# Two-layer decoder forward pass with attention, selective scan and quantized feed-forward blocks

A Trainium2 kernel in Tile, and a series of changes to it. Each change is traced through the code, then its result is given.

The kernel runs four batches of 512 tokens by 512 features through two decoder layers: linear attention, a selective scan, a ternary feed-forward block, grouped attention, cross-attention and a table-coded feed-forward block. Most matmuls on the Tensor engine take operands split into a high and a low part, accumulate in PSUM tiles of the pools `psa` and `psm`, and are evacuated by the Scalar and Vector engines. Weights, keys, values and row statistics are staged in DRAM tiles and loaded back into rotating tags of the SBUF pool `sb`, while constants stay in pool `c`. Generators such as `stage_A` and `stage_F1`, and the queues `mp` and `fillers`, interleave the stages in the order in which the code is written. Tile tracks the reads and writes of every tile, places the semaphores and hands a slot on when all accessors of its earlier tile are done.

## The inputs

The reference program's inputs, by name, type and shape:

~~~text
x: float32 [4, 512, 512]
ctx_1024: float32 [4, 512, 256]
L0_attn_q_w: float32 [512, 512]
L0_attn_q_b: float32 [512]
L0_attn_k_w: float32 [512, 512]
L0_attn_k_b: float32 [512]
L0_attn_v_w: float32 [512, 512]
L0_attn_v_b: float32 [512]
L0_attn_o_w: float32 [512, 512]
L0_attn_o_b: float32 [512]
L0_xattn_in_proj_w: float32 [512, 256]
L0_xattn_conv_w: float32 [512, 1, 4]
L0_xattn_conv_b: float32 [512]
L0_xattn_x_proj_w: float32 [48, 512]
L0_xattn_dt_proj_w: float32 [512, 16]
L0_xattn_dt_proj_b: float32 [512]
L0_xattn_A_log: float32 [512, 16]
L0_xattn_D: float32 [512]
L0_ffn_w_fc: float32 [1280, 512]
L0_ffn_w_proj: float32 [512, 1280]
L1_attn_weight_qkv: float32 [768, 512]
L1_attn_weight_proj: float32 [512, 512]
L1_xattn_Wq: float32 [512, 2048]
L1_xattn_Wk: float32 [256, 2048]
L1_xattn_Wv: float32 [256, 2048]
L1_xattn_Wo: float32 [2048, 512]
L1_xattn_gq: float32 [128]
L1_xattn_gk: float32 [128]
L1_ffn_lut: float32 [16]
L1_ffn_gate_idx: int32 [1376, 512]
L1_ffn_up_idx: int32 [1376, 512]
L1_ffn_down_idx: int32 [512, 1376]
~~~

## The kernel

This version passes the check below.

~~~python
from collections import deque
from contextlib import ExitStack
import numpy as np
import concourse.bass as bass
import concourse.tile as tile
from concourse import mybir
from concourse.masks import make_identity
from concourse._compat import with_exitstack
F32 = mybir.dt.float32
F32R = mybir.dt.float32r
I32 = mybir.dt.int32
AF = mybir.ActivationFunctionType
ALU = mybir.AluOpType
AX = mybir.AxisListType
NB = 4
T = 512
D = 512
SP_QUADS = (
    (-2.321687378756357, 0.43240706918640565),
    (-1.4247363777333693, 2.702104908211726),
    (-0.0822521082478041, 3.2574703000495675),
    (1.0093577039499766, 1.1060629067889431),
)
SP_LEAD = 0.005232681294100975
MAGIC = 1597463040.0
SQ128 = 11.313708498984761
@with_exitstack
def decoder_kernel(ctx: ExitStack, tc: tile.TileContext, a: dict, out: bass.AP):
    nc = tc.nc
    V, S, G, PE, DM = nc.vector, nc.scalar, nc.gpsimd, nc.tensor, nc.sync
    def pool(name, bufs, **kw):
        return ctx.enter_context(tc.tile_pool(name=name, bufs=bufs, **kw))
    cpool = pool("c", 1)
    psa = pool("psa", 1, space=bass.MemoryType.PSUM)
    psm = pool("psm", 4, space=bass.MemoryType.PSUM)
    dram = pool("dr", 1, space=bass.MemoryType.DRAM)
    sb = pool("sb", 2)
    def mm_ps():
        return psm.tile([128, 512], F32, tag="mm", name="mmps")
    def tile2(tag, bufs, dt=F32, shape=(128, 512)):
        return sb.tile(list(shape), dt, tag=tag, name=tag, bufs=bufs)
    def tmp():
        return tile2("tmp", 5)
    ident = cpool.tile([128, 128], F32, name="ident")
    make_identity(nc, ident[:])
    ones32 = cpool.tile([128, 32], F32, name="ones32")
    V.memset(ones32[:], 1.0 / 128)
    onesN = cpool.tile([128, 128], F32, name="onesN")
    V.memset(onesN[:], 1.0)
    ones2 = cpool.tile([128, 128], F32R, name="ones2")
    V.tensor_copy(ones2[:], onesN[:])
    mask32 = cpool.tile([128, 128], F32, name="mask32")
    V.memset(mask32[:], 0.0)
    mask4 = cpool.tile([128, 4], F32, name="mask4")
    V.memset(mask4[:], 0.0)
    for j in range(4):
        V.memset(mask32[32 * j:32 * j + 32, 32 * j:32 * j + 32], 1.0)
        V.memset(mask4[32 * j:32 * j + 32, j:j + 1], 1.0)
    def cload(name, shape):
        t = cpool.tile(list(shape), F32, name="c_" + name)
        DM.dma_start(t[:], a[name])
        return t
    conv_w = cload("conv_w", (128, 4, 4))
    conv_b = cload("conv_b", (128, 4))
    dtb = cload("dt_b", (128, 4))
    Dp = cload("Dp", (128, 4))
    V.tensor_scalar(Dp[:], Dp[:], 0.5, None, ALU.mult)
    Aneg = cload("A_log", (128, 64))
    S.activation(Aneg[:], Aneg[:], AF.Exp)
    V.tensor_scalar(Aneg[:], Aneg[:], -1.0, None, ALU.mult)
    xpw = cload("x_projT", (128, 4, 128))
    bq = cload("q_b", (128, 4))
    xsc = cpool.tile([128, 1], F32, name="xsc")
    V.memset(xsc[:], 0.5)
    V.tensor_reduce(xsc[0:32, :], ident[0:32, 16:32], AX.X, ALU.add)
    V.tensor_scalar(xsc[0:32, :], xsc[0:32, :], -0.25, 0.5, ALU.mult, ALU.add)
    nbq = cpool.tile([128, 4], F32, name="nbq")
    V.tensor_scalar(nbq[:], bq[:], -1.0, None, ALU.mult)
    spc = cpool.tile([128, 4], F32, name="spc")
    for i, (qa, _) in enumerate(SP_QUADS):
        V.memset(spc[:, i:i + 1], qa)
    browt = cpool.tile([66, 512], F32R, name="browt")
    dtw = cload("dt_projT", (128, 128))
    brow = {}
    dA = []
    NDA = 2
    for i in range(NDA):
        t = cpool.tile([128, 2, 512], F32, name=f"dA{i}")
        G.memset(t[:, :, 0:1], 0.0)
        dA.append(t)
    dA_i = [0]
    gqk = cpool.tile([128, 1], F32, name="gqk")
    nguard = cpool.tile([128, 1], F32, name="nguard")
    lutb = cpool.tile([128, 16], F32, name="lutb")
    lutd = cpool.tile([128, 8], F32, name="lutd")
    def consts_brow():
        for bi, nm in enumerate(("k_b", "v_b", "o_b")):
            p0 = 32 * bi
            r0 = tmp()
            hi, lo = tile2("hh", 3, F32R), tile2("hl", 3, F32R)
            DM.dma_start(r0[0:1, :], a[nm])
            V.tensor_copy(hi[0:1, :], r0[0:1, :])
            V.tensor_tensor(lo[0:1, :], r0[0:1, :], hi[0:1, :], ALU.subtract)
            DM.dma_start(browt[p0:p0 + 1, :].bitcast(F32), hi[0:1, :].bitcast(F32))
            DM.dma_start(browt[p0 + 1:p0 + 2, :].bitcast(F32), lo[0:1, :].bitcast(F32))
            brow[nm] = (ones2[p0:p0 + 2, :], browt[p0:p0 + 2, :])
    def consts_late():
        gq = cload("gq", (128, 1))
        gk = cload("gk", (128, 1))
        V.tensor_tensor(gqk[:], gq[:], gk[:], ALU.mult)
        DM.dma_start(lutb[:], a["lut"].broadcast_to([128, 16]))
        lv = lutb[:].rearrange("p (j two) -> p j two", two=2)
        V.tensor_tensor(lutd[:], lv[:, :, 1], lv[:, :, 0], ALU.subtract)
        grow = tmp()
        DM.dma_start(grow[:, 0:128], a["gq_row"].broadcast_to([128, 128]))
        DM.dma_start(grow[:, 128:256], a["gk_row"].broadcast_to([128, 128]))
        V.tensor_tensor(grow[:, 0:128], grow[:, 0:128], grow[:, 128:256], ALU.mult)
        V.scalar_tensor_tensor(grow[:, 128:256], grow[:, 0:128], -1.0, grow[:, 0:128], ALU.mult, ALU.max)
        V.tensor_reduce(nguard[:], grow[:, 128:256], AX.X, ALU.max)
        V.tensor_scalar(nguard[:], nguard[:], -SQ128, 60.0, ALU.mult, ALU.add)
        V.tensor_scalar(nguard[:], nguard[:], 0.0, None, ALU.min)
    def dscr(name, shape, dt=F32):
        return dram.tile(list(shape), dt, name="d_" + name, tag="d_" + name)
    NCH = dict(q_w=4, k_w=4, v_w=4, o_w=4, in_w=2, wq_a=4, wkv_a=2, wp_a=4,
               Wq=16, Wk=8, Wv=8, Wo=16, gate=10, up=10, down=10)
    wsc = {k: [dscr(f"{k}{c}", (128, 2, 512)) for c in range(n)] for k, n in NCH.items()}
    wsc["gateL"] = [dscr("gateL", (128, 2, 384))]
    wsc["upL"] = [dscr("upL", (128, 2, 384))]
    wsc["downL"] = [dscr("downL", (96, 2, 512))]
    wsc["fc"] = [dscr(f"fc{c}", (128, 512)) for c in range(10)]
    wsc["pj"] = [dscr(f"pj{c}", (128, 512)) for c in range(10)]
    wsc["ctx"] = [dscr(f"ctx{c}", (128, 2, 512)) for c in range(8)]
    x1_d = [[dscr(f"x1_{b}_{k}", (128, 512)) for k in range(4)] for b in range(NB)]
    xs_d = [[dscr(f"xs_{b}_{k}", (128, 512)) for k in range(4)] for b in range(NB)]
    xo_d = [[dscr(f"xo_{b}_{k}", (128, 512)) for k in range(4)] for b in range(NB)]
    bc_d = [dscr(f"bc{b}", (32, 512)) for b in range(NB)]
    K_d = [[dscr(f"K{b}_{h}", (128, 2, 512)) for h in range(16)] for b in range(NB)]
    V_d = [[[dscr(f"V{b}_{g}_{k}", (128, 4, 129)) for k in range(4)] for g in range(4)] for b in range(NB)]
    sk_d = [[dscr(f"sk{b}_{g}", (4, 512)) for g in range(4)] for b in range(NB)]
    sq_d = [[dscr(f"sq{b}_{g}", (4, 512)) for g in range(4)] for b in range(NB)]
    rq_d = [[dscr(f"rq{b}_{g}", (4, 512)) for g in range(4)] for b in range(NB)]
    kv_d = [[dscr(f"kv{b}_{k}", (128, 256)) for k in range(4)] for b in range(NB)]
    def split_raw(src, hi, lo, p=128):
        raw = tile2("xe", 2)
        DM.dma_start(raw[:p], src)
        S.copy(hi, raw[:p])
        G.tensor_tensor(lo, raw[:p], hi, ALU.subtract)
    have = set()
    def wload(name, c, p=128, w=512, keep=True):
        t = sb.tile([128, 2, w], F32R, tag="wst", name="wst", bufs=6)
        if (name, c) in have or name in ("gate", "up", "down", "gateL", "upL", "downL"):
            DM.dma_start(t[:p].bitcast(F32), wsc[name][c])
        else:
            split_raw(a[name][c], t[:p, 0, :], t[:p, 1, :], p)
            if keep:
                G.dma_start(wsc[name][c], t[:p].bitcast(F32))
                have.add((name, c))
        return t
    tern = {}
    def tern_stats(name):
        acc = cpool.tile([128, 10], F32, name="ta_" + name)
        for c in range(10):
            raw = tile2("rb", 2)
            DM.dma_start(raw[:], a[name][c])
            S.activation(raw[:], raw[:], AF.Abs, accum_out=acc[:, c:c + 1])
        s1 = cpool.tile([128, 1], F32, name="ts_" + name)
        V.tensor_reduce(s1[:], acc[:], AX.X, ALU.add)
        ps = mm_ps()
        PE.matmul(ps[:, 0:1], onesN[:], s1[:], start=True, stop=True)
        m = cpool.tile([128, 3], F32, name="tm_" + name)
        V.tensor_scalar(m[:, 0:1], ps[:, 0:1], 1.0 / 655360.0, 1e-5, ALU.mult, ALU.max)
        V.tensor_scalar(m[:, 1:2], m[:, 0:1], 0.7, None, ALU.mult)
        V.tensor_scalar(m[:, 2:3], m[:, 1:2], -1.0, None, ALU.mult)
        tern[name] = m
    def tern_scale():
        s = cpool.tile([128, 1], F32, name="tsc")
        mf, mp = tern["fc"], tern["pj"]
        V.tensor_tensor(s[:], mf[:, 0:1], mf[:, 0:1], ALU.mult)
        V.tensor_tensor(s[:], s[:], mp[:, 0:1], ALU.mult)
        tern["all"] = s
    def tern_prep(name):
        m = tern[name]
        for c in range(10):
            for o in (0, 256):
                q = sb.tile([128, 256], F32, tag="l_leaf", name="l_leaf", bufs=4)
                lt = sb.tile([128, 256], F32, tag="l_bit", name="l_bit", bufs=4)
                raw = q[:]
                DM.dma_start(raw, a[name][c][:, o:o + 256])
                V.tensor_scalar(lt[:], raw, m[:, 2:3], None, ALU.is_lt)
                V.scalar_tensor_tensor(q[:], raw, m[:, 1:2], lt[:], ALU.is_gt, ALU.subtract)
                G.dma_start(wsc[name][c][:, o:o + 256], q[:])
    def tern_load(name, c):
        q = tile2("pt", 4, F32R)
        DM.dma_start(q[:].bitcast(F32), wsc[name][c])
        return q
    def prep_lut(name, c, p=128, w=512):
        hw = w // 2
        for o in (0, hw):
            bits = []
            for k in range(4):
                bits.append(sb.tile([128, 256], I32, tag="l_bit", name="l_bit", bufs=4))
            idx = bits[3]
            DM.dma_start(idx[:p, :hw], a[name][c][:, o:o + hw])
            for k in range(4):
                V.tensor_scalar(bits[k][:p, :hw], idx[:p, :hw], 1 << k, None, ALU.bitwise_and)
            st = []
            for j in range(8):
                t = sb.tile([128, 256], F32, tag="l_leaf", name="l_leaf", bufs=4)
                if j % 2 == 0:
                    S.activation(t[:p, :hw], bits[0][:p, :hw], AF.Identity,
                                 scale=lutd[:p, j:j + 1], bias=lutb[:p, 2 * j:2 * j + 1])
                else:
                    G.tensor_scalar(t[:p, :hw], bits[0][:p, :hw], lutd[:p, j:j + 1],
                                    lutb[:p, 2 * j:2 * j + 1], ALU.mult, ALU.add)
                cur = (t, 0)
                while st and st[-1][1] == cur[1]:
                    lo_t, lev = st.pop()
                    V.copy_predicated(lo_t[:p, :hw], bits[lev + 1][:p, :hw], cur[0][:p, :hw])
                    cur = (lo_t, lev + 1)
                st.append(cur)
            w_t = st[0][0]
            hl = sb.tile([128, 2, 256], F32R, tag="l_hl", name="l_hl", bufs=1)
            S.copy(hl[:p, 0, :hw], w_t[:p, :hw])
            G.tensor_tensor(hl[:p, 1, :hw], w_t[:p, :hw], hl[:p, 0, :hw], ALU.subtract)
            G.dma_start(wsc[name][c][:, :, o:o + hw], hl[:p, :, :hw].bitcast(F32))
    def mm3(ps, lh, ll, rh, rl, start, stop):
        PE.matmul(ps, lh, rh, start=start, stop=False)
        PE.matmul(ps, lh, rl, start=False, stop=False)
        PE.matmul(ps, ll, rh, start=False, stop=stop)
    def rsqrt(src, w, eps, post=None):
        m = sb.tile([128, 16], F32, tag="rs_m", name="rs_m", bufs=3)
        hv = sb.tile([128, 16], F32, tag="rs_h", name="rs_h", bufs=3)
        y = sb.tile([128, 16], F32, tag="rs_y", name="rs_y", bufs=4)
        t = sb.tile([128, 16], F32, tag="rs_t", name="rs_t", bufs=3)
        it = sb.tile([128, 16], I32, tag="rs_i", name="rs_i", bufs=3)
        V.tensor_scalar(m[:, :w], src, eps, None, ALU.add)
        V.tensor_scalar(hv[:, :w], m[:, :w], -0.5, None, ALU.mult)
        V.tensor_scalar(it[:, :w], m[:, :w].bitcast(I32), 1, None, ALU.logical_shift_right)
        V.tensor_scalar(y[:, :w].bitcast(I32), it[:, :w], -1.0, MAGIC, ALU.mult, ALU.add)
        for i in range(3):
            V.tensor_tensor(t[:, :w], y[:, :w], y[:, :w], ALU.mult)
            V.tensor_tensor(t[:, :w], t[:, :w], hv[:, :w], ALU.mult)
            V.scalar_tensor_tensor(y[:, :w], t[:, :w], 1.5, y[:, :w], ALU.add, ALU.mult)
        if post is not None:
            V.tensor_scalar(y[:, :w], y[:, :w], post, None, ALU.mult)
        return y
    def ln_stats(mv, k, x):
        st = sb.tile([128, 6], F32, tag="bst", name="bst", bufs=4)
        V.bn_stats(st[:], x)
        V.bn_aggr(mv[:, k, :], st[:])
    def new_mv():
        return sb.tile([128, 4, 2], F32, tag="mv", name="mv", bufs=3)
    def ln_apply(x, mv, k, r, eng):
        if eng is V:
            V.tensor_scalar(x, x, mv[:, k, 0:1], r[:, k:k + 1], ALU.subtract, ALU.mult)
        else:
            nm = sb.tile([128, 1], F32, tag="nm", name="nm", bufs=4)
            V.scalar_tensor_tensor(nm[:], mv[:, k, 0:1], -1.0, r[:, k:k + 1], ALU.mult, ALU.mult)
            if eng is S:
                S.activation(x, x, AF.Identity, scale=r[:, k:k + 1], bias=nm[:])
            else:
                G.tensor_scalar(x, x, r[:, k:k + 1], nm[:], ALU.mult, ALU.add)
    def layernorm(xr, engs=(None, None, None, None)):
        mv = new_mv()
        for tb in range(4):
            ln_stats(mv, tb, xr[:, tb, :])
        r = rsqrt(mv[:, :, 1], 4, 1e-5)
        for tb in range(4):
            ln_apply(xr[:, tb, :], mv, tb, r, engs[tb] or V)
    def ln1(x):
        mv = new_mv()
        ln_stats(mv, 0, x)
        r = rsqrt(mv[:, 0:1, 1], 1, 1e-5)
        ln_apply(x, mv, 0, r, V)
    def new_xT():
        h = sb.tile([128, 4, 512], F32R, tag="xTh", name="xTh", bufs=1)
        l = sb.tile([128, 4, 512], F32R, tag="xTl", name="xTl", bufs=1)
        return h, l
    def transpose_split(src, h, l):
        ps = mm_ps()
        for fb in range(4):
            PE.transpose(ps[:, fb * 128:(fb + 1) * 128], src[:, fb * 128:(fb + 1) * 128], ident[:])
        pv = ps[:].rearrange("p (f t) -> p f t", f=4)
        S.copy(h, pv)
        V.tensor_tensor(l, pv, h, ALU.subtract)
    def to_xT(src):
        h, l = new_xT()
        for tb in range(4):
            ts = slice(tb * 128, tb * 128 + 128)
            transpose_split(src(tb), h[:, :, ts], l[:, :, ts])
        return h, l
    def accs():
        return [psa.tile([128, 512], F32, tag=f"acc{i}", name=f"acc{i}") for i in range(4)]
    fillers = deque()
    def fill(n=1):
        for _ in range(n):
            if fillers:
                fillers.popleft()()
    ow = []
    def load_ow():
        for kb in range(4):
            if kb < 2:
                t = tile2("kt", 2, F32R, (128, 2, 512))
                hi, lo = t[:, 0, :], t[:, 1, :]
            else:
                hi, lo = tile2("qh", 2, F32R)[:], tile2("ql", 2, F32R)[:]
            split_raw(a["o_w"][kb], hi, lo)
            ow.append((hi, lo))
    def stage_A(b):
        h, l = new_xT()
        for kb in range(4):
            raw = tmp()
            DM.dma_start(raw[:], a["xT"][b, kb])
            S.copy(h[:, kb, :], raw[:])
            G.tensor_tensor(l[:, kb, :], raw[:], h[:, kb, :], ALU.subtract)
        qp = []
        for ob in range(4):
            w = wload("q_w", ob)
            ps = mm_ps()
            for kb in range(4):
                ks = slice(kb * 128, kb * 128 + 128)
                mm3(ps[:], w[:, 0, ks], w[:, 1, ks], h[:, kb, :], l[:, kb, :], kb == 0, kb == 3)
            t, e = tile2("qg", 6), tmp()
            S.activation(e[:], ps[:], AF.Relu, scale=-1.0, bias=nbq[:, ob:ob + 1])
            S.activation(e[:], e[:], AF.Exp, scale=-1.0)
            S.activation(t[:], ps[:], AF.Relu, bias=bq[:, ob:ob + 1])
            G.tensor_tensor(t[:], t[:], e[:], ALU.add)
            qp.append(t)
            yield
        kw = [wload("k_w", kb) for kb in range(4)]
        kp = []
        for tb in range(4):
            ts = slice(tb * 128, tb * 128 + 128)
            ps = mm_ps()
            PE.matmul(ps[:], *brow["k_b"], start=True, stop=False)
            for kb in range(4):
                mm3(ps[:], h[:, kb, ts], l[:, kb, ts], kw[kb][:, 0, :], kw[kb][:, 1, :], False, kb == 3)
            t, e = tile2("pt", 4), tmp()
            S.activation(e[:], ps[:], AF.Relu, scale=-1.0)
            S.activation(e[:], e[:], AF.Exp, scale=-1.0)
            V.scalar_tensor_tensor(t[:], ps[:], 0.0, e[:], ALU.max, ALU.add)
            kp.append(t)
            yield
        vw = [wload("v_w", kb) for kb in range(4)]
        vv = []
        for tb in range(4):
            ts = slice(tb * 128, tb * 128 + 128)
            ps = mm_ps()
            PE.matmul(ps[:], *brow["v_b"], start=True, stop=False)
            for kb in range(4):
                mm3(ps[:], h[:, kb, ts], l[:, kb, ts], vw[kb][:, 0, :], vw[kb][:, 1, :], False, kb == 3)
            t = tile2("sq", 4, shape=(128, 4, 129))
            S.copy(t[:, :, 0:128], ps[:].rearrange("p (g e) -> p g e", g=4))
            G.memset(t[:, :, 128:129], 1.0)
            vv.append(t)
            yield
        kvt = tile2("vh", 2, shape=(128, 4, 132))
        kvm = [kvt[:, g, :] for g in range(4)]
        for g in range(4):
            ps = mm_ps()
            gs = slice(g * 128, g * 128 + 128)
            for tb in range(4):
                PE.matmul(ps[:, 0:129], kp[tb][:, gs], vv[tb][:, g, :], start=tb == 0, stop=tb == 3)
            t = kvm[g]
            V.tensor_tensor(t[:, 0:128], ps[:, 0:128], mask32[:], ALU.mult)
            V.tensor_scalar(t[:, 128:132], mask4[:], ps[:, 128:129], None, ALU.mult)
        yield
        prev = None
        for tb in range(5):
            nxt = None
            if tb < 4:
                ts = slice(tb * 128, tb * 128 + 128)
                at = tmp()
                for hf in range(2):
                    ps = mm_ps()
                    for g2 in range(2):
                        g = 2 * hf + g2
                        PE.matmul(ps[:, g2 * 132:g2 * 132 + 132], qp[g][:, ts], kvm[g], start=True, stop=True)
                    pv = ps[:, 0:264].rearrange("p (g e) -> p g e", g=2)
                    rz = sb.tile([128, 2, 4], F32, tag="A_rz", name="A_rz", bufs=4)
                    V.tensor_scalar(rz[:], pv[:, :, 128:132], 1e-6, None, ALU.add)
                    V.reciprocal(rz[:], rz[:])
                    V.tensor_tensor(
                        at[:, hf * 256:hf * 256 + 256].rearrange("p (g h d) -> p g h d", g=2, h=4),
                        pv[:, :, 0:128].rearrange("p g (h d) -> p g h d", h=4),
                        rz[:].unsqueeze(3).broadcast_to([128, 2, 4, 32]), ALU.mult)
                nxt = (tb, at)
            if prev is not None:
                ptb, pat = prev
                ah, al = tile2("hh", 3, F32R, (128, 4, 128)), tile2("hl", 3, F32R, (128, 4, 128))
                transpose_split(pat[:], ah[:], al[:])
                xt = tile2("on", 2)
                DM.dma_start(xt[:], a["x_tok"][b][:, ptb, :])
                ps = mm_ps()
                PE.matmul(ps[:], *brow["o_b"], start=True, stop=False)
                for kb in range(4):
                    mm3(ps[:], ah[:, kb, :], al[:, kb, :], ow[kb][0], ow[kb][1], False, kb == 3)
                V.tensor_tensor(xt[:], ps[:], xt[:], ALU.add)
                ln1(xt[:])
                DM.dma_start(x1_d[b][ptb], xt[:])
            prev = nxt
            yield
    mst = {}
    def units_MP(b):
        st = {}
        def start():
            st["u"] = sb.tile([128, 4, 512], F32, tag="M_u", name="M_u", bufs=1)
            st["dt"] = sb.tile([128, 4, 512], F32, tag="M_dt", name="M_dt", bufs=1)
            st["v"] = sb.tile([128, 4, 512], F32, tag="M_v", name="M_v", bufs=1)
            mst[b] = st
        def conv(d2):
            if d2 == 0:
                start()
            u = st["u"]
            ct = [wload("ctx", 2 * b + kb) for kb in range(2)]
            w = [wload("in_w", kb) for kb in range(2)]
            for db in (2 * d2, 2 * d2 + 1):
                dsl = slice(db * 128, db * 128 + 128)
                ps = mm_ps()
                for kb in range(2):
                    mm3(ps[:], w[kb][:, 0, dsl], w[kb][:, 1, dsl], ct[kb][:, 0, :], ct[kb][:, 1, :],
                        kb == 0, kb == 1)
                pad = tile2("rms", 1, shape=(128, 516))
                G.memset(pad[:, 0:3], 0.0)
                S.copy(pad[:, 3:515], ps[:])
                c = tmp()
                V.tensor_scalar(c[:], pad[:, 0:512], conv_w[:, db, 0:1], conv_b[:, db:db + 1], ALU.mult, ALU.add)
                for j in range(1, 4):
                    V.scalar_tensor_tensor(c[:], pad[:, j:j + 512], conv_w[:, db, j:j + 1], c[:], ALU.mult, ALU.add)
                th = tmp()
                S.activation(th[:], c[:], AF.Tanh, scale=0.5)
                V.scalar_tensor_tensor(u[:, db, :], th[:], 1.0, c[:], ALU.add, ALU.mult)
        def xproj():
            u = st["u"]
            ps = mm_ps()
            for db in range(4):
                PE.matmul(ps[:], xpw[:, db, :], u[:, db, :], start=db == 0, stop=db == 3)
            xd = tile2("M_xd", 1)
            S.activation(xd[:], ps[:], AF.Identity, scale=xsc[:])
            DM.dma_start(bc_d[b][0:16, :], xd[16:32, :])
            DM.dma_start(bc_d[b][16:32, :], xd[48:64, :])
            st["xd"] = xd
        def dtp(db):
            u, dt, v, xd = st["u"], st["dt"], st["v"], st["xd"]
            dsl = slice(db * 128, db * 128 + 128)
            ps = mm_ps()
            rs = slice(32 * db, 32 * db + 16)
            PE.matmul(ps[:], dtw[rs, :], xd[rs, :], start=True, stop=True)
            e, acc = tmp(), tmp()
            S.activation(e[:], ps[:], AF.Abs, bias=dtb[:, db:db + 1])
            S.activation(e[:], e[:], AF.Exp, scale=-1.0)
            V.tensor_scalar(dt[:, db, :], ps[:], dtb[:, db:db + 1], 0.0, ALU.add, ALU.max)
            for i, (_, qb) in enumerate(SP_QUADS):
                q = tmp()
                S.activation(q[:], e[:], AF.Square, bias=spc[:, i:i + 1])
                V.scalar_tensor_tensor(acc[:], q[:], qb, e[:] if i == 0 else acc[:], ALU.add, ALU.mult)
            V.scalar_tensor_tensor(dt[:, db, :], acc[:], SP_LEAD, dt[:, db, :], ALU.mult, ALU.add)
            G.tensor_tensor(v[:, db, :], u[:, db, :], dt[:, db, :], ALU.mult)
            G.tensor_scalar(u[:, db, :], u[:, db, :], Dp[:, db:db + 1], 0.0, ALU.mult, ALU.add)
        return [lambda: conv(0), lambda: conv(1), xproj] + [lambda db=db: dtp(db) for db in range(4)]
    def stage_M(b):
        y, dt, v = mst[b]["u"], mst[b]["dt"], mst[b]["v"]
        for n2 in range(8):
            Bt = sb.tile([128, 2, 512], F32, tag="M_BC", name="M_BC", bufs=3)
            Ct = sb.tile([128, 2, 512], F32, tag="M_BC", name="M_BC", bufs=3)
            DM.dma_start(Bt[:], bc_d[b][2 * n2:2 * n2 + 2, :].rearrange("(o n) t -> o n t", o=1).broadcast_to([128, 2, 512]))
            DM.dma_start(Ct[:], bc_d[b][16 + 2 * n2:18 + 2 * n2, :].rearrange("(o n) t -> o n t", o=1).broadcast_to([128, 2, 512]))
            for db in range(4):
                da = dA[dA_i[0] % NDA]
                dA_i[0] += 1
                for j in range(2):
                    n = 2 * n2 + j
                    S.activation(da[:, j, 1:512], dt[:, db, 1:512], AF.Exp, scale=Aneg[:, db * 16 + n:db * 16 + n + 1])
                s = sb.tile([128, 2, 512], F32, tag="M_s", name="M_s", bufs=2)
                V.tensor_tensor(s[:], v[:, db:db + 1, :].broadcast_to([128, 2, 512]), Bt[:], ALU.mult)
                sf = s[:].rearrange("p n t -> p (n t)")
                V.tensor_tensor_scan(sf, da[:].rearrange("p n t -> p (n t)"), sf, 0.0, ALU.mult, ALU.add)
                V.tensor_tensor(s[:], s[:], Ct[:], ALU.mult)
                G.tensor_tensor(y[:, db, :], s[:, 0, :], y[:, db, :], ALU.add)
                G.tensor_tensor(y[:, db, :], s[:, 1, :], y[:, db, :], ALU.add)
    def stage_G(b):
        y = mst[b]["u"]
        xr = sb.tile([128, 4, 512], F32, tag="xr", name="xr", bufs=1)
        for k in range(4):
            DM.dma_start(xr[:, k, :], x1_d[b][k])
        for db in range(4):
            sg = tmp()
            S.activation(sg[:], xr[:, db, :], AF.Tanh, scale=0.5)
            V.scalar_tensor_tensor(sg[:], sg[:], 1.0, xr[:, db, :], ALU.add, ALU.mult)
            V.scalar_tensor_tensor(y[:, db, :], sg[:], 0.5, y[:, db, :], ALU.mult, ALU.mult)
        for lb in range(4):
            ps = mm_ps()
            for db in range(4):
                PE.transpose(ps[:, db * 128:db * 128 + 128], y[:, db, lb * 128:lb * 128 + 128], ident[:])
            V.tensor_tensor(xr[:, lb, :], ps[:], xr[:, lb, :], ALU.add)
        layernorm(xr, (V, S, V, G))
        return xr
    def stage_F0(xr, side):
        h, l = to_xT(lambda tb: xr[:, tb, :])
        acc = accs()
        prev = None
        for c in range(11):
            nxt = None
            if c < 10:
                w = tern_load("fc", c)
                ps = mm_ps()
                for kb in range(4):
                    ks = slice(kb * 128, kb * 128 + 128)
                    PE.matmul(ps[:], w[:, ks], h[:, kb, :], start=kb == 0, stop=False)
                    PE.matmul(ps[:], w[:, ks], l[:, kb, :], start=False, stop=kb == 3)
                r = tmp()
                S.activation(r[:], ps[:], AF.Relu)
                hh, hl = tile2("hh", 3, F32R), tile2("hl", 3, F32R)
                S.activation(hh[:], r[:], AF.Square)
                V.scalar_tensor_tensor(r[:], ps[:], 0.0, r[:], ALU.max, ALU.mult)
                V.tensor_tensor(hl[:], r[:], hh[:], ALU.subtract)
                nxt = (hh, hl, tern_load("pj", c))
            if prev is not None:
                hh, hl, wp = prev
                for tb in range(4):
                    ts = slice(tb * 128, tb * 128 + 128)
                    PE.matmul(acc[tb][:], hh[:, ts], wp[:], start=c == 1, stop=False)
                    PE.matmul(acc[tb][:], hl[:, ts], wp[:], start=False, stop=c == 10)
            prev = nxt
            if side and c >= 2:
                side.popleft()()
        while side:
            side.popleft()()
        for tb in range(4):
            V.scalar_tensor_tensor(xr[:, tb, :], acc[tb][:], tern["all"][:], xr[:, tb, :], ALU.mult, ALU.add)
        layernorm(xr, (V, S, V, G))
    def stage_L1A_qkv(b, xr):
        h, l = to_xT(lambda tb: xr[:, tb, :])
        wq = [wload("wq_a", kb) for kb in range(4)]
        wkv = [wload("wkv_a", c) for c in range(2)]
        qs = []
        for tb in range(4):
            ts = slice(tb * 128, tb * 128 + 128)
            psq = mm_ps()
            for kb in range(4):
                mm3(psq[:], h[:, kb, ts], l[:, kb, ts], wq[kb][:, 0, :], wq[kb][:, 1, :], kb == 0, kb == 3)
            psk = mm_ps()
            for kb in range(4):
                c, o = kb // 2, (kb % 2) * 256
                mm3(psk[:, 0:256], h[:, kb, ts], l[:, kb, ts], wkv[c][:, 0, o:o + 256], wkv[c][:, 1, o:o + 256],
                    kb == 0, kb == 3)
            q = tile2("pt", 4)
            S.copy(q[:], psq[:])
            qs.append(q)
            t = tile2("sq", 4, shape=(128, 256))
            S.copy(t[:], psk[:, 0:256])
            S.dma_start(kv_d[b][tb], t[:])
        return qs
    def stage_L1A_att(b, tb, q):
        n = b + 1
        kvt = tile2("kt", 2, shape=(128, 4, 256))
        kvs = []
        for j in range(n):
            DM.dma_start(kvt[:, j, :], kv_d[j][tb])
            kvs.append(kvt[:, j, :])
        sc = sb.tile([128, 4, 16], F32, tag="L_sc", name="L_sc", bufs=2)
        q4 = q[:].rearrange("p (k r d) -> p k r d", k=4, r=4)
        for j in range(n):
            pr = tile2("qh", 2)
            kj = kvs[j][:, 0:128].rearrange("p (k d) -> p k d", k=4).unsqueeze(2).broadcast_to([128, 4, 4, 32])
            V.tensor_tensor(pr[:].rearrange("p (k r d) -> p k r d", k=4, r=4), q4, kj, ALU.mult)
            V.tensor_reduce(sc[:, j, :], pr[:].rearrange("p (h d) -> p h d", h=16), AX.X, ALU.add)
        mx = sb.tile([128, 16], F32, tag="L_mx", name="L_mx", bufs=2)
        if n == 1:
            V.tensor_copy(mx[:], sc[:, 0, :])
        else:
            V.tensor_tensor(mx[:], sc[:, 0, :], sc[:, 1, :], ALU.max)
            for j in range(2, n):
                V.tensor_tensor(mx[:], mx[:], sc[:, j, :], ALU.max)
        V.tensor_tensor(sc[:, :n, :], sc[:, :n, :], mx[:].unsqueeze(1).broadcast_to([128, n, 16]), ALU.subtract)
        S.activation(sc[:, :n, :], sc[:, :n, :], AF.Exp, scale=float(1.0 / np.sqrt(32.0)))
        sm = sb.tile([128, 16], F32, tag="L_sm", name="L_sm", bufs=2)
        if n == 1:
            V.tensor_copy(sm[:], sc[:, 0, :])
        else:
            V.tensor_tensor(sm[:], sc[:, 0, :], sc[:, 1, :], ALU.add)
            for j in range(2, n):
                V.tensor_tensor(sm[:], sm[:], sc[:, j, :], ALU.add)
        V.reciprocal(sm[:], sm[:])
        V.tensor_tensor(sc[:, :n, :], sc[:, :n, :], sm[:].unsqueeze(1).broadcast_to([128, n, 16]), ALU.mult)
        o = tile2("on", 2)
        for j in range(n):
            dst = o if j == 0 else tile2("qh", 2)
            pj = sc[:, j, :].rearrange("p (k r) -> p k r", k=4).unsqueeze(3).broadcast_to([128, 4, 4, 32])
            vj = kvs[j][:, 128:256].rearrange("p (k d) -> p k d", k=4).unsqueeze(2).broadcast_to([128, 4, 4, 32])
            V.tensor_tensor(dst[:].rearrange("p (k r d) -> p k r d", k=4, r=4), pj, vj, ALU.mult)
            if j > 0:
                G.tensor_tensor(o[:], dst[:], o[:], ALU.add)
        return o
    def stage_L1A_out(b, tbs, os_, xr):
        ohl = []
        for o in os_:
            oh, ol = tile2("hh", 3, F32R, (128, 4, 128)), tile2("hl", 3, F32R, (128, 4, 128))
            transpose_split(o[:], oh[:], ol[:])
            ohl.append((oh, ol))
        wp = [wload("wp_a", kb) for kb in range(4)]
        for tb, (oh, ol) in zip(tbs, ohl):
            ps = mm_ps()
            for kb in range(4):
                mm3(ps[:], oh[:, kb, :], ol[:, kb, :], wp[kb][:, 0, :], wp[kb][:, 1, :], kb == 0, kb == 3)
            V.tensor_tensor(xr[:, tb, :], ps[:], xr[:, tb, :], ALU.add)
    def rms_rows(sqs, dst):
        ps = mm_ps()
        for j in range(4):
            PE.matmul(ps[32 * j:32 * j + 32, :], ones32[:], sqs[j][:], start=True, stop=True)
        t = tile2("rms", 1)
        S.copy(t[:], ps[:])
        S.dma_start(dst, t[0:128:32, :])
    def unit_KV(b, g):
        ct = [wload("ctx", 2 * b + kb) for kb in range(2)]
        wk = [wload("Wk", 2 * g + kb) for kb in range(2)]
        sqs = []
        for hd in range(4):
            hs = slice(hd * 128, hd * 128 + 128)
            ps = mm_ps()
            for kb in range(2):
                mm3(ps[:], wk[kb][:, 0, hs], wk[kb][:, 1, hs], ct[kb][:, 0, :], ct[kb][:, 1, :], kb == 0, kb == 1)
            sq = tile2("sq", 4)
            S.activation(sq[:], ps[:], AF.Square)
            sqs.append(sq)
            kt = tile2("kt", 2, F32R, (128, 2, 512))
            S.copy(kt[:, 0, :], ps[:])
            V.tensor_tensor(kt[:, 1, :], ps[:], kt[:, 0, :], ALU.subtract)
            DM.dma_start(K_d[b][4 * g + hd], kt[:].bitcast(F32))
        wv = [wload("Wv", 2 * g + kb) for kb in range(2)]
        for kvb in range(4):
            ks = slice(kvb * 128, kvb * 128 + 128)
            ps = mm_ps()
            for kb in range(2):
                mm3(ps[:], ct[kb][:, 0, ks], ct[kb][:, 1, ks], wv[kb][:, 0, :], wv[kb][:, 1, :], kb == 0, kb == 1)
            t = tile2("vh", 2, shape=(128, 4, 132))[:, :, 0:129]
            S.copy(t[:, :, 0:128], ps[:].rearrange("p (g e) -> p g e", g=4))
            G.memset(t[:, :, 128:129], 1.0)
            S.dma_start(V_d[b][g][kvb], t[:])
            if kvb == 0:
                rms_rows(sqs, sk_d[b][g])
    def units_KV(b):
        return [lambda g=g: unit_KV(b, g) for g in range(4)]
    LOOK = 6
    def stage_X(b, xr, hook=None):
        for k in range(4):
            DM.dma_start(xs_d[b][k], xr[:, k, :])
        h, l = to_xT(lambda tb: xr[:, tb, :])
        acc = accs()
        qg, rks, sqs, qn = {}, {}, {}, {}
        def proj(i):
            g, hd = i // 4, i % 4
            ps = mm_ps()
            w = wload("Wq", i)
            for kb in range(4):
                ks = slice(kb * 128, kb * 128 + 128)
                mm3(ps[:], w[:, 0, ks], w[:, 1, ks], h[:, kb, :], l[:, kb, :], kb == 0, kb == 3)
            sq = tile2("sq", 4)
            S.activation(sq[:], ps[:], AF.Square)
            sqs[i] = sq
            t = tile2("qg", 6)
            S.activation(t[:], ps[:], AF.Identity, scale=gqk[:])
            qg[i] = t
            if hd == 3:
                rms_rows([sqs[4 * g + j] for j in range(4)], sq_d[b][g])
                cq = sb.tile([128, 16], F32, tag="cq", name="cq", bufs=2)
                DM.dma_start(cq[:], sq_d[b][g][:].rearrange("h (p c) -> (h p) c", c=16))
                r = rsqrt(cq[:], 16, 1e-5)
                DM.dma_start(rq_d[b][g][:].rearrange("h (p c) -> (h p) c", c=16), r[:])
                ck = sb.tile([128, 16], F32, tag="ck", name="ck", bufs=2)
                DM.dma_start(ck[:], sk_d[b][g][:].rearrange("h (k p) -> p (h k)", p=128))
                rk = sb.tile([128, 16], F32, tag="rk", name="rk", bufs=3)
                V.tensor_copy(rk[:], rsqrt(ck[:], 16, 1e-5, post=1.0 / SQ128)[:])
                rks[g] = rk
        def norm(i):
            g, hd = i // 4, i % 4
            rb = tile2("rb", 2)
            DM.dma_start(rb[:], rq_d[b][g][hd:hd + 1, :].broadcast_to([128, 512]))
            t = qg.pop(i)
            V.tensor_tensor(t[:], t[:], rb[:], ALU.mult)
            qh, ql = tile2("qh", 2, F32R), tile2("ql", 2, F32R)
            S.copy(qh[:], t[:])
            G.tensor_tensor(ql[:], t[:], qh[:], ALU.subtract)
            qn[i] = (qh, ql)
        def score(i):
            g, hd = i // 4, i % 4
            kt = tile2("kt", 2, F32R, (128, 2, 512))
            DM.dma_start(kt[:].bitcast(F32), K_d[b][i])
            qh, ql = qn.pop(i)
            pt = []
            for kvb in range(4):
                ks = slice(kvb * 128, kvb * 128 + 128)
                ps = mm_ps()
                mm3(ps[:], kt[:, 0, ks], kt[:, 1, ks], qh[:], ql[:], True, True)
                p = tile2("pt", 4)
                S.activation(p[:], ps[:], AF.Exp, scale=rks[g][:, 4 * hd + kvb:4 * hd + kvb + 1], bias=nguard[:])
                pt.append(p)
            return pt
        def pv(i, pt):
            g, hd = i // 4, i % 4
            vt = tile2("vh", 2, shape=(128, 4, 132))[:, :, 0:129]
            for k in range(4):
                DM.dma_start(vt[:, k, :], V_d[b][g][k][:, hd, :])
            on = tile2("on", 2)
            for q2 in range(2):
                ps = mm_ps()
                for j in range(2):
                    qs = slice((2 * q2 + j) * 128, (2 * q2 + j) * 128 + 128)
                    for kvb in range(4):
                        PE.matmul(ps[:, j * 129:j * 129 + 129], pt[kvb][:, qs], vt[:, kvb, :],
                                  start=kvb == 0, stop=kvb == 3)
                pv_ = ps[:, 0:258].rearrange("p (i e) -> p i e", i=2)
                rz = sb.tile([128, 2, 1], F32, tag="X_rz", name="X_rz", bufs=4)
                V.reciprocal(rz[:], pv_[:, :, 128:129])
                V.tensor_tensor(on[:, q2 * 256:q2 * 256 + 256].rearrange("p (i e) -> p i e", i=2),
                                pv_[:, :, 0:128], rz[:].broadcast_to([128, 2, 128]), ALU.mult)
            return on
        def trn(on):
            oh, ol = tile2("hh", 3, F32R, (128, 4, 128)), tile2("hl", 3, F32R, (128, 4, 128))
            transpose_split(on[:], oh[:], ol[:])
            return oh, ol
        def wo(i, o2):
            oh, ol = o2
            w = wload("Wo", i)
            for tb in range(4):
                mm3(acc[tb][:], oh[:, tb, :], ol[:, tb, :], w[:, 0, :], w[:, 1, :], i == 0, i == 15)
        for i in range(4):
            proj(i)
        if b > 1:
            fill(1)
        for i in range(4, LOOK):
            proj(i)
        norm(0)
        on = None
        for i in range(16):
            pt = score(i)
            o2 = trn(on) if i else None
            if i + LOOK < 16:
                proj(i + LOOK)
            if i + 1 < 16:
                norm(i + 1)
            if hook is not None and i == 11:
                hook()
            if i:
                wo(i - 1, o2)
            on = pv(i, pt)
        wo(15, trn(on))
        return acc
    def stage_X_end(b, acc):
        for tb in range(4):
            t = tile2("xe", 2)
            DM.dma_start(t[:], xs_d[b][tb])
            V.tensor_tensor(t[:], acc[tb][:], t[:], ALU.add)
            ln1(t[:])
            DM.dma_start(xo_d[b][tb], t[:])
    def stage_F1(b):
        def get(tb):
            t = tile2("xe", 2)
            DM.dma_start(t[:], xo_d[b][tb])
            return t[:]
        h, l = to_xT(get)
        yield
        acc = accs()
        prev = None
        for c in range(12):
            nxt = None
            if c < 11:
                last = c == 10
                m = 96 if last else 128
                sfx, cc = ("L", 0) if last else ("", c)
                pss = []
                for nm in ("gate", "up"):
                    w = wload(nm + sfx, cc, w=4 * m)
                    ps = mm_ps()
                    for kb in range(4):
                        ks = slice(kb * m, kb * m + m)
                        mm3(ps[:m, :], w[:, 0, ks], w[:, 1, ks], h[:, kb, :], l[:, kb, :], kb == 0, kb == 3)
                    pss.append(ps)
                s = tmp()
                S.activation(s[:m, :], pss[0][:m, :], AF.Tanh, scale=0.5)
                V.scalar_tensor_tensor(s[:m, :], s[:m, :], 1.0, pss[0][:m, :], ALU.add, ALU.mult)
                V.tensor_tensor(s[:m, :], s[:m, :], pss[1][:m, :], ALU.mult)
                hh, hl = tile2("hh", 3, F32R), tile2("hl", 3, F32R)
                S.copy(hh[:m, :], s[:m, :])
                V.tensor_tensor(hl[:m, :], s[:m, :], hh[:m, :], ALU.subtract)
                nxt = (hh, hl, wload("down" + sfx, cc, p=m), m)
            if prev is not None:
                hh, hl, wd, m = prev
                for tb in range(4):
                    ts = slice(tb * 128, tb * 128 + 128)
                    mm3(acc[tb][:], hh[:m, ts], hl[:m, ts], wd[:m, 0, :], wd[:m, 1, :], c == 1, c == 11)
            prev = nxt
            yield
        if b == NB - 1:
            xr = sb.tile([128, 4, 512], F32, tag="xr", name="xr", bufs=1)
            for tb in range(4):
                DM.dma_start(xr[:, tb, :], xo_d[b][tb])
            for tb in range(4):
                V.scalar_tensor_tensor(xr[:, tb, :], acc[tb][:], 0.5, xr[:, tb, :], ALU.mult, ALU.add)
            layernorm(xr, (V, S, G, V))
            ts_ = [xr[:, tb, :] for tb in range(4)]
        for tb in range(4):
            if b < NB - 1:
                t = tile2("xe", 2)
                DM.dma_start(t[:], xo_d[b][tb])
                V.scalar_tensor_tensor(t[:], acc[tb][:], 0.5, t[:], ALU.mult, ALU.add)
                ln1(t[:])
                src = t[:]
            else:
                src = ts_[tb]
            DM.dma_start(out[b * 512 + tb * 128:b * 512 + tb * 128 + 128, :], src)
    mp = deque(units_MP(0))
    consts_brow()
    gens = stage_A(0)
    for i in range(13):
        next(gens)
        if mp and i >= 1:
            mp.popleft()()
    load_ow()
    consts_late()
    tern_stats("fc")
    tern_stats("pj")
    tern_scale()
    tern_prep("fc")
    tern_prep("pj")
    for b in range(1, NB):
        nxt = stage_A(b)
        for i in range(5):
            next(gens, None)
            next(nxt)
        next(gens, None)
        for i in range(8):
            next(nxt)
        gens = nxt
    for _ in gens:
        pass
    stage_M(0)
    luts = [(nm, c, 128, 512) for c in range(10) for nm in ("gate", "up", "down")]
    luts += [("gateL", 0, 128, 384), ("upL", 0, 128, 384), ("downL", 0, 96, 512)]
    for b in range(NB):
        fillers.extend(units_KV(b))
    xr = stage_G(0)
    for b in range(NB):
        fill(1)
        stage_F0(xr, deque(units_MP(b + 1)) if b + 1 < NB else deque())
        fill(1)
        qs = stage_L1A_qkv(b, xr)
        f1 = stage_F1(b - 2) if b > 1 else iter(())
        if b < 2:
            fill(1)
        if b == 2:
            for x in luts:
                prep_lut(*x)
        for _ in range(3):
            next(f1, None)
        os_ = []
        for tb in range(4):
            os_.append(stage_L1A_att(b, tb, qs[tb]))
            next(f1, None)
            next(f1, None)
            if tb % 2:
                stage_L1A_out(b, (tb - 1, tb), os_, xr)
                os_ = []
                if b < 2:
                    fill(1)
        layernorm(xr, (V, S, V, G))
        for _ in f1:
            pass
        last = stage_F1(NB - 2) if b == NB - 1 else None
        acc = stage_X(b, xr, None if last is None else lambda: next(last))
        if b + 1 < NB:
            stage_M(b + 1)
            xr = stage_G(b + 1)
        stage_X_end(b, acc)
    f1 = stage_F1(NB - 1)
    for _ in range(11):
        next(last)
    next(f1)
    for _ in last:
        pass
    for _ in f1:
        pass
def _kmajor(wT):
    return wT.reshape(-1, 128, wT.shape[1])
def _layout(i):
    def oblk(wT, nblk):
        return wT.reshape(4, 128, nblk, 128).transpose(2, 1, 0, 3).reshape(nblk, 128, 512)
    def col4(v):
        return v.reshape(4, 128).T
    d = {}
    x = i["x"]
    d["x_tok"] = x.reshape(4, 4, 128, 512).transpose(0, 2, 1, 3)
    d["xT"] = x.transpose(0, 2, 1).reshape(4, 4, 128, 512)
    d["ctx"] = i["ctx_1024"].transpose(0, 2, 1).reshape(8, 128, 512)
    d["q_w"] = oblk(i["L0_attn_q_w"].T, 4)
    for k in "kvo":
        d[k + "_w"] = _kmajor(i[f"L0_attn_{k}_w"].T)
        d[k + "_b"] = i[f"L0_attn_{k}_b"].reshape(1, 512)
    d["q_b"] = col4(i["L0_attn_q_b"])
    d["in_w"] = _kmajor(i["L0_xattn_in_proj_w"].T)
    d["conv_w"] = i["L0_xattn_conv_w"].reshape(4, 128, 4).transpose(1, 0, 2)
    d["conv_b"] = col4(i["L0_xattn_conv_b"])
    xp, dt_ = i["L0_xattn_x_proj_w"], range(16)
    d["x_projT"] = xp[[*dt_, *range(16, 32), *dt_, *range(32, 48), *dt_, *range(32, 48), *dt_, *range(32, 48)]].T.reshape(4, 128, 128).transpose(1, 0, 2)
    d["dt_projT"] = np.zeros((4, 32, 128), np.float32)
    d["dt_projT"][:, 0:16, :] = i["L0_xattn_dt_proj_w"].reshape(4, 128, 16).transpose(0, 2, 1)
    d["dt_projT"] = d["dt_projT"].reshape(128, 128)
    d["dt_b"] = col4(i["L0_xattn_dt_proj_b"])
    d["A_log"] = i["L0_xattn_A_log"].reshape(4, 128, 16).transpose(1, 0, 2).reshape(128, 64)
    d["Dp"] = col4(i["L0_xattn_D"])
    d["fc"] = oblk(i["L0_ffn_w_fc"].T, 10)
    d["pj"] = _kmajor(i["L0_ffn_w_proj"].T)
    wqkv = i["L1_attn_weight_qkv"].reshape(4, 6, 32, 512)
    d["wq_a"] = _kmajor(wqkv[:, 0:4].reshape(512, 512).T)
    kv = np.concatenate([wqkv[:, 4].reshape(128, 512), wqkv[:, 5].reshape(128, 512)], 0).T
    d["wkv_a"] = kv.reshape(2, 2, 128, 256).transpose(0, 2, 1, 3).reshape(2, 128, 512)
    d["wp_a"] = _kmajor(i["L1_attn_weight_proj"].T)
    def grp(w):
        kb = w.shape[0] // 128
        return w.reshape(kb, 128, 4, 512).transpose(2, 0, 1, 3).reshape(4 * kb, 128, 512)
    d["Wq"] = oblk(i["L1_xattn_Wq"], 16)
    d["Wk"] = grp(i["L1_xattn_Wk"])
    d["Wv"] = grp(i["L1_xattn_Wv"])
    d["Wo"] = _kmajor(i["L1_xattn_Wo"])
    d["gq"] = i["L1_xattn_gq"].reshape(128, 1)
    d["gk"] = i["L1_xattn_gk"].reshape(128, 1)
    d["gq_row"] = i["L1_xattn_gq"].reshape(1, 128)
    d["gk_row"] = i["L1_xattn_gk"].reshape(1, 128)
    d["lut"] = i["L1_ffn_lut"].reshape(1, 16)
    for nm in ("gate", "up"):
        w = i[f"L1_ffn_{nm}_idx"].T
        d[nm] = oblk(w[:, :1280], 10)
        d[nm + "L"] = w[:, 1280:].reshape(4, 128, 96).transpose(1, 0, 2).reshape(1, 128, 384)
    w = i["L1_ffn_down_idx"].T
    d["down"] = w[:1280].reshape(10, 128, 512)
    d["downL"] = w[1280:].reshape(1, 96, 512)
    return d
def kernel(**inputs):
    import concourse.bacc as _bacc
    import concourse.tile as _tile
    from concourse.bass_utils import run_bass_kernel_spmd as _run
    arrays = {"in_" + k: np.ascontiguousarray(v)
              for k, v in _layout({k: np.asarray(v) for k, v in inputs.items()}).items()}
    nc = _bacc.Bacc("TRN2", target_bir_lowering=False, num_devices=1)
    args = {k[3:]: nc.dram_tensor(k, v.shape, mybir.dt.from_np(v.dtype), kind="ExternalInput").ap()
            for k, v in arrays.items()}
    o = nc.dram_tensor("out_0", (2048, 512), F32, kind="ExternalOutput").ap()
    with _tile.TileContext(nc) as tc:
        decoder_kernel(tc, args, o)
    r = _run(nc, [arrays], core_ids=[0])
    return np.asarray(r.results[0]["out_0"]).reshape(4, 512, 512)
~~~

## The check

Each version is built for the chip and then run in the instruction-level simulator with its race detector on. The run must end, and the outputs must be finite and agree with the reference within bounds. A version can fail by a data race (a PSUM bank conflict among them), a semaphore race, a deadlock, NaN or inf, wrong values, a read of memory that it has not written, or a refusal by the build. The simulator fills memory that was never written with NaN and refuses most reads of bytes that still belong to an earlier tile. Tile gives a tile its slot at its first write; tiles of one tag take their slots in the order in which the code first writes them, while other ready work may be reordered; a deadlock over slots is found when the kernel is built.

## Change 1, to the kernel above

~~~diff
--- before.py
+++ after.py
@@ -375,7 +375,7 @@
                     ps = mm_ps()
                     for g2 in range(2):
                         g = 2 * hf + g2
-                        PE.matmul(ps[:, g2 * 132:g2 * 132 + 132], qp[g][:, ts], kvm[g], start=True, stop=True)
+                        PE.matmul(ps[:, g2 * 132:g2 * 132 + 132], qp[g][:, ts], kvm[g][:], start=True, stop=True)
                     pv = ps[:, 0:264].rearrange("p (g e) -> p g e", g=2)
                     rz = sb.tile([128, 2, 4], F32, tag="A_rz", name="A_rz", bufs=4)
                     V.tensor_scalar(rz[:], pv[:, :, 128:132], 1e-6, None, ALU.add)
@@ -698,7 +698,7 @@
             return pt
         def pv(i, pt):
             g, hd = i // 4, i % 4
-            vt = tile2("vh", 2, shape=(128, 4, 132))[:, :, 0:129]
+            vt = tile2("vh", 2, shape=(128, 4, 129))
             for k in range(4):
                 DM.dma_start(vt[:, k, :], V_d[b][g][k][:, hd, :])
             on = tile2("on", 2)
~~~

The change indexes `kvm[g]` with `[:]` in the attention matmul of `stage_A`, and makes `vt` in `pv` a whole 129-column `vh` tile instead of a slice of a 132-column one. Two things are to be checked: whether `kvm[g][:]` names the same 132 columns as `kvm[g]`, and whether a `vh` tile of 129 columns shares slots correctly with the 132-column tiles of that tag.

`kvm = [kvt[:, g, :] for g in range(4)]` makes each `kvm[g]` a view of 128 partitions by 132 columns. `[:]` takes the whole partition axis and leaves the columns alone, so the matmul reads the 132 columns that the two masking instructions wrote. The two products of one `ps` fill columns 0 to 263 of a bank. Each is a lone matmul, and the Trainium skill's page "PSUM — Partial Sum Buffer" says that a starting matmul clears bits, not data, so the second leaves the first intact.

A `vh` slot takes the tag's largest tile, 4 x 132 x 4 = 2,112 bytes, set by `kvt` and by `unit_KV`. The new `vt` needs 4 x 129 x 4 = 2,064 bytes. Its four loads write `vt[:, k, :]`, 129 columns each, and the matmuls read the same 129. `for _ in gens: pass` ends the use of `kvt` before the first `unit_KV` or `pv`. Each later tile is read only inside its own call, so the two slots rotate freely.

Verdict: it passes the check.

Result: the version passed the check.

## Change 2, to the kernel above

~~~diff
--- before.py
+++ after.py
@@ -361,9 +361,10 @@
             gs = slice(g * 128, g * 128 + 128)
             for tb in range(4):
                 PE.matmul(ps[:, 0:129], kp[tb][:, gs], vv[tb][:, g, :], start=tb == 0, stop=tb == 3)
-            t = kvm[g]
+            t = sb.tile([128, 132], F32, tag="A_kv", name="A_kv", bufs=4)
             V.tensor_tensor(t[:, 0:128], ps[:, 0:128], mask32[:], ALU.mult)
             V.tensor_scalar(t[:, 128:132], mask4[:], ps[:, 128:129], None, ALU.mult)
+            kvm.append(t)
         yield
         prev = None
         for tb in range(5):
~~~

The change writes each masked group of `stage_A` into its own `A_kv` tile with four slots and appends that tile to `kvm`. Two things are to be checked: whether the `kvm[g]` that the attention matmul reads is the memory that the masking instructions wrote, and whether the four `A_kv` slots are free again when the next batch first writes them.

`kvm = [kvt[:, g, :] for g in range(4)]` stays, so `kvm.append(t)` puts the new tiles at indices 4 to 7. The matmul reads `kvm[g]` with `g` 0 to 3, views of `kvt`, which no instruction writes any more. That is a read of unwritten memory, but it matters only once the pools have been placed. Nothing reads the `A_kv` tiles, so their four slots do come free.

Pool `sb` is sized at build time: per tag, `bufs` times the largest tile, padded to 32 bytes. Tags of whole-KiB tiles (`wst` 24, `M_u`, `M_dt`, `M_v` 24, `xTh`, `xTl` 16 and so on) come to 174 KiB. `sq` 8,320, `vh` 4,224, `rms` 2,080 and the small tags 2,848 bytes make it 191.0625 KiB. `A_kv` adds 4 x 544 = 2,176 bytes, giving 193.1875. Pool `c` holds 16,064 bytes, 15.6875 KiB. The Trainium skill's page "SBUF — State Buffer" leaves 224 - 16 = 208 KiB; the two pools need 208.875, so `sb` cannot be placed.

Verdict: the build refuses it.

Result: the version was refused by the build.

~~~text
ValueError: Not enough space for pool "sb" with 193.1875 kb per partition, max_allocated=0 in MemoryType.SB. There was 192.15625 kb per partition left
  Pool allocated at kernel.py:32
  line 950, in kernel: decoder_kernel(tc, args, o)
~~~

## Change 3, on top of change 1

~~~diff
--- before.py
+++ after.py
@@ -354,16 +354,16 @@
             G.memset(t[:, :, 128:129], 1.0)
             vv.append(t)
             yield
-        kvt = tile2("vh", 2, shape=(128, 4, 132))
-        kvm = [kvt[:, g, :] for g in range(4)]
+        kvm = []
         for g in range(4):
             ps = mm_ps()
             gs = slice(g * 128, g * 128 + 128)
             for tb in range(4):
                 PE.matmul(ps[:, 0:129], kp[tb][:, gs], vv[tb][:, g, :], start=tb == 0, stop=tb == 3)
-            t = kvm[g]
+            t = sb.tile([128, 132], F32, tag="A_kv", name="A_kv", bufs=4)
             V.tensor_tensor(t[:, 0:128], ps[:, 0:128], mask32[:], ALU.mult)
             V.tensor_scalar(t[:, 128:132], mask4[:], ps[:, 128:129], None, ALU.mult)
+            kvm.append(t)
         yield
         prev = None
         for tb in range(5):
@@ -633,7 +633,7 @@
             ps = mm_ps()
             for kb in range(2):
                 mm3(ps[:], ct[kb][:, 0, ks], ct[kb][:, 1, ks], wv[kb][:, 0, :], wv[kb][:, 1, :], kb == 0, kb == 1)
-            t = tile2("vh", 2, shape=(128, 4, 132))[:, :, 0:129]
+            t = tile2("vh", 2, shape=(128, 4, 129))
             S.copy(t[:, :, 0:128], ps[:].rearrange("p (g e) -> p g e", g=4))
             G.memset(t[:, :, 128:129], 1.0)
             S.dma_start(V_d[b][g][kvb], t[:])
~~~

The change replaces the shared `kvt` tile of `stage_A` with four `A_kv` tiles collected in an empty `kvm`, and allocates the value tile of `unit_KV` with 129 columns. Two things are to be checked: whether the added `A_kv` slots fit in SBUF beside the other pools, and whether each batch's reads of `kvm` come before the next batch's first writes to `A_kv`.

An `A_kv` tile is 132 x 4 = 528 bytes, padded to 544, and `bufs=4` makes 2,176. Every `vh` tile is now 129 columns wide once `kvt` is gone: 2,064 bytes, padded to 2,080, two slots 4,160. The tags of whole-KiB tiles in `sb` sum to 174 KiB. `sq` 8,320, `vh` 4,160, `rms` 2,080 and the small tags 2,848 bytes add exactly 17 KiB, so with `A_kv` the pool needs 193.125 KiB. Pool `c` holds 16,064 bytes, 15.6875 KiB, of which the two `dA` tiles are 8. Together that is 208.8125 KiB. The Trainium skill's page "SBUF — State Buffer" gives 224 KiB less 16 KiB of descriptor scratch, 208, so `sb` does not fit.

The order of batches is sound. `stage_A` masks in its step 13 and reads `kvm` in the first four of the five steps after. The batch loop runs the old generator's five in `for i in range(5):`, and the new one reaches step 13 only at the end of `for i in range(8):`. The build still stops, because the two pools exceed the budget by more than 0.8 KiB.

Verdict: the build refuses it.

Result: the version was refused by the build.

~~~text
ValueError: Not enough space for pool "sb" with 193.125 kb per partition, max_allocated=0 in MemoryType.SB. There was 192.15625 kb per partition left
  Pool allocated at kernel.py:32
  line 949, in kernel: decoder_kernel(tc, args, o)
~~~

## Change 4, to the kernel above

~~~diff
--- before.py
+++ after.py
@@ -300,8 +300,9 @@
     def load_ow():
         for kb in range(4):
             if kb < 2:
-                t = tile2("kt", 2, F32R, (128, 2, 512))
-                hi, lo = t[:, 0, :], t[:, 1, :]
+                if kb == 0:
+                    t = sb.tile([128, 4, 512], F32R, tag="xr", name="ow", bufs=1)
+                hi, lo = t[:, 2 * kb, :], t[:, 2 * kb + 1, :]
             else:
                 hi, lo = tile2("qh", 2, F32R)[:], tile2("ql", 2, F32R)[:]
             split_raw(a["o_w"][kb], hi, lo)
~~~

The change keeps the first two blocks of `o_w` in one four-row tile under tag `xr` instead of two `kt` tiles. Two things are to be checked: whether every read of `ow` by `stage_A` precedes the first write of the next `xr` tile in `stage_G`, and whether the `hi` and `lo` slices for `kb` 0 and 1 are disjoint parts of the same `t`.

`stage_A` reads `ow[kb][0]` and `ow[kb][1]` only in its last five steps. The batch loop runs those for batches 0 to 2, and `for _ in gens: pass` runs them for batch 3, all ahead of `xr = stage_G(0)`. Tag `xr` has `bufs=1`, and its tiles take the slot in code order: first the tile of `load_ow`, then the one of `stage_G`. The first is released when all its accessors are done, so the loads from `x1_d` wait for the matmuls of batch 3. Those matmuls need nothing from the `xr` tile of `stage_G`, so no circle forms.

`t` is allocated when `kb == 0` and is still bound when `kb` is 1. The index `2 * kb` gives rows 0 and 1, then rows 2 and 3, so the four slices are disjoint. `split_raw` fills each `hi` with `S.copy` and each `lo` with `G.tensor_tensor`, over 128 partitions and 512 columns. Four rows of 2,048 bytes are 8,192, exactly the size of an `xr` slot, so `sb` does not grow.

Verdict: it passes the check.

Result: the version passed the check.

## Change 5, on top of change 1

~~~diff
--- before.py
+++ after.py
@@ -429,7 +429,7 @@
                     V.scalar_tensor_tensor(c[:], pad[:, j:j + 512], conv_w[:, db, j:j + 1], c[:], ALU.mult, ALU.add)
                 th = tmp()
                 S.activation(th[:], c[:], AF.Tanh, scale=0.5)
-                V.scalar_tensor_tensor(u[:, db, :], th[:], 1.0, c[:], ALU.add, ALU.mult)
+                G.scalar_tensor_tensor(u[:, db, :], th[:], 1.0, c[:], ALU.add, ALU.mult)
         def xproj():
             u = st["u"]
             ps = mm_ps()
@@ -698,7 +698,7 @@
             return pt
         def pv(i, pt):
             g, hd = i // 4, i % 4
-            vt = tile2("vh", 2, shape=(128, 4, 129))
+            vt = tile2("vh", 2, shape=(128, 4, 132))[:, :, 0:129]
             for k in range(4):
                 DM.dma_start(vt[:, k, :], V_d[b][g][k][:, hd, :])
             on = tile2("on", 2)
~~~

The change moves the last instruction of `conv`, which writes `u`, from the Vector engine to GpSimd, and makes `vt` in `pv` a 129-column slice of a 132-column `vh` tile. Two things are to be checked: whether GpSimd accepts `scalar_tensor_tensor` on `th`, `c` and `u` when the kernel is built, and whether the loads of `vt` write every column that the matmuls read.

The edited line ends each `db` pass of `conv`: `G.scalar_tensor_tensor(u[:, db, :], th[:], 1.0, c[:], ALU.add, ALU.mult)`. `th`, `c` and `u` are tiles of the SBUF pool `sb`, so the bar on GpSimd touching PSUM plays no part. What decides is the engine. Every other `scalar_tensor_tensor` of the kernel is issued through `V`, while `G` is given `tensor_tensor`, `tensor_scalar`, `memset` and DMAs. A `scalar_tensor_tensor` runs only on the Vector engine, so the build refuses it on `G`. It gets there early: in the first loop `mp.popleft()()` starts at `i` = 1 with `conv(0)`, whose pass with `db` = 0 reaches the line.

The loads of `vt` are sound on their own. Four transfers, `k` 0 to 3, each write the 129 columns of `vt[:, k, :]`, and the matmuls read `vt[:, kvb, :]`, the same 129. Columns 129 to 131 of the 132-column tile have no reader. That part of the code is not reached, since `conv(0)` is traced before any `stage_X`.

Verdict: the build refuses it.

Result: the version was refused by the build.

~~~text
ValueError: I-648: Engine Pool is invalid for TensorScalarPtr instruction. Must be DVE. A scalar_tensor_tensor runs only on the Vector engine (DVE), and the compiler refuses the program. Use nc.vector.scalar_tensor_tensor
  line 949, in kernel: decoder_kernel(tc, args, o)
  line 818, in decoder_kernel: mp.popleft()()
  line 460, in <lambda>: return [lambda: conv(0), lambda: conv(1), xproj] + [lambda db=db: dtp(db) for db in range(4)]
  line 432, in conv: G.scalar_tensor_tensor(u[:, db, :], th[:], 1.0, c[:], ALU.add, ALU.mult)
~~~

## Change 6, to the kernel above

~~~diff
--- before.py
+++ after.py
@@ -455,7 +455,7 @@
                 S.activation(q[:], e[:], AF.Square, bias=spc[:, i:i + 1])
                 V.scalar_tensor_tensor(acc[:], q[:], qb, e[:] if i == 0 else acc[:], ALU.add, ALU.mult)
             V.scalar_tensor_tensor(dt[:, db, :], acc[:], SP_LEAD, dt[:, db, :], ALU.mult, ALU.add)
-            G.tensor_tensor(v[:, db, :], u[:, db, :], dt[:, db, :], ALU.mult)
+            G.scalar_tensor_tensor(v[:, db, :], u[:, db, :], 0.5, dt[:, db, :], ALU.mult, ALU.mult)
             G.tensor_scalar(u[:, db, :], u[:, db, :], Dp[:, db:db + 1], 0.0, ALU.mult, ALU.add)
         return [lambda: conv(0), lambda: conv(1), xproj] + [lambda db=db: dtp(db) for db in range(4)]
     def stage_M(b):
@@ -476,8 +476,8 @@
                 sf = s[:].rearrange("p n t -> p (n t)")
                 V.tensor_tensor_scan(sf, da[:].rearrange("p n t -> p (n t)"), sf, 0.0, ALU.mult, ALU.add)
                 V.tensor_tensor(s[:], s[:], Ct[:], ALU.mult)
-                G.tensor_tensor(y[:, db, :], s[:, 0, :], y[:, db, :], ALU.add)
-                G.tensor_tensor(y[:, db, :], s[:, 1, :], y[:, db, :], ALU.add)
+                G.scalar_tensor_tensor(y[:, db, :], s[:, 0, :], 1.0, y[:, db, :], ALU.mult, ALU.add)
+                G.scalar_tensor_tensor(y[:, db, :], s[:, 1, :], 1.0, y[:, db, :], ALU.mult, ALU.add)
     def stage_G(b):
         y = mst[b]["u"]
         xr = sb.tile([128, 4, 512], F32, tag="xr", name="xr", bufs=1)
@@ -486,7 +486,7 @@
         for db in range(4):
             sg = tmp()
             S.activation(sg[:], xr[:, db, :], AF.Tanh, scale=0.5)
-            V.scalar_tensor_tensor(sg[:], sg[:], 1.0, xr[:, db, :], ALU.add, ALU.mult)
+            G.scalar_tensor_tensor(sg[:], sg[:], 1.0, xr[:, db, :], ALU.add, ALU.mult)
             V.scalar_tensor_tensor(y[:, db, :], sg[:], 0.5, y[:, db, :], ALU.mult, ALU.mult)
         for lb in range(4):
             ps = mm_ps()
~~~

The change turns the GpSimd instructions that write `v` and `y` into `scalar_tensor_tensor`, with a factor 0.5 on `v`, and moves one such instruction of `stage_G` from Vector to GpSimd. Two things are to be checked: whether GpSimd accepts `scalar_tensor_tensor` when the kernel is built, and whether the factors in `u`, `v`, `xsc` and `Dp` together give the reference scale.

`units_MP(0)` queues `conv(0)`, `conv(1)`, `xproj` and then `dtp(0)`, and the first loop pops one per step from `i` = 1. At `i` = 4 the build traces `dtp(0)`, which issues `G.scalar_tensor_tensor(v[:, db, :], u[:, db, :], 0.5, dt[:, db, :], ALU.mult, ALU.mult)`. Its operands are all in SBUF, but a `scalar_tensor_tensor` runs only on the Vector engine; the instructions of that name that the diff leaves alone all go through `V`. The build refuses this one. The edited lines of `stage_M` and `stage_G` break the same rule and are traced later.

The factor is a second fault. `u` is `(tanh(c/2) + 1) * c`, twice the SiLU. `Dp` is halved to match. `xsc` is 0.5 in general but 0.25 on rows 16 to 31, which `xproj` stores as `B`, so `B` arrives halved and cancels the 2 in `v = u * dt`. With 0.5 on `v` as well, the scan's input is half the reference. Those values arise only when instructions run, so the refusal in `dtp(0)` comes first.

Verdict: the build refuses it.

Result: the version was refused by the build.

~~~text
ValueError: I-833: Engine Pool is invalid for TensorScalarPtr instruction. Must be DVE. A scalar_tensor_tensor runs only on the Vector engine (DVE), and the compiler refuses the program. Use nc.vector.scalar_tensor_tensor
  line 949, in kernel: decoder_kernel(tc, args, o)
  line 818, in decoder_kernel: mp.popleft()()
  line 460, in <lambda>: return [lambda: conv(0), lambda: conv(1), xproj] + [lambda db=db: dtp(db) for db in range(4)]
  line 458, in dtp: G.scalar_tensor_tensor(v[:, db, :], u[:, db, :], 0.5, dt[:, db, :], ALU.mult, ALU.mult)
~~~
